# A change to a kernel

A Trainium2 kernel in raw Bass. Each change is traced through the code before it is run; then its result is given, and at the end why.

## The inputs

From the reference program:

~~~python
kernel_name = 'mk_early_fusion_embed_d1_tok_img768_r4_2b1ecd'
~~~

The reference program's inputs, by name, type and shape:

~~~text
x: float32 [64, 3, 224, 224]
x_txt: int32 [64, 32]
L0_tok_ln_gamma: float32 [3840]
L0_tok_ln_beta: float32 [3840]
L0_tok_W: float32 [3840, 192]
L0_tok_b: float32 [192]
L0_txt_tok_table: float32 [50257, 192]
L0_txt_pos_table: float32 [16, 192]
L0_txt_carry_W: float32 [192, 192]
L0_attn_Wqkv_w: float32 [576, 192]
L0_attn_Wqkv_b: float32 [576]
L0_attn_Wproj_w: float32 [192, 192]
L0_attn_Wproj_b: float32 [192]
L0_ffn_w1: float32 [768, 192]
L0_ffn_g1: float32 [192]
L0_ffn_w2: float32 [192, 768]
L0_ffn_g2: float32 [768]
~~~

## The kernel

This version passes the check below. Parts that the changes do not touch are left out, as marked.

~~~python
import itertools
import math
from contextlib import ExitStack
import concourse.bass as bass
from concourse import mybir
F32 = mybir.dt.float32
BF16 = mybir.dt.bfloat16
F16 = mybir.dt.float16
I32 = mybir.dt.int32
ALU = mybir.AluOpType
ACT = mybir.ActivationFunctionType
AX_X = mybir.AxisListType.X
IMAGES, CH, SIDE, PATCH = 64, 3, 224, 16
GRID = SIDE // PATCH
IMG_TOK, TXT_TOK, DIM = GRID * GRID, 32, 192
TOK = IMG_TOK + TXT_TOK
SHIFTS = 5
PATCH_DIM = PATCH * PATCH * SHIFTS * CH
HEADS, HD = 12, 16
HIDDEN = 4 * DIM
BASE = 16
ROWS_A = 8
TA = ROWS_A * GRID
TBI = IMG_TOK - TA
TB = TOK - TA
HALF = DIM // 2
GROUPS, PER = 3, 4
OFFS = PATCH // 2
LO, UP = CH * (PATCH + 2), 64
EDGE = CH * PATCH // OFFS
HI = UP + LO + EDGE
SK = TOK + TB
NCH = HIDDEN // 128
MAGIC16 = 1536.0
MAGIC32 = 12582912.0
NEG = -4.0e10
EPS_LN, EPS_RMS = 1e-5, 1e-6
LIMIT, ROWB, TEXT, V_SETUP = 23, 30, 33, 37
WIDE = HIDDEN + 4
EARLY = 4
RAW_ROWS = 112
N_W = HIDDEN * DIM
MULT = 2 * OFFS
C_F32 = 128 + 128 + MULT + 1
PAIR = 2
STEPS = HEADS // PAIR
Q_SPAN = 32768.0
C_SEL = GROUPS * TB
BLOCKS = 4
C_TRI = C_SEL + BLOCKS * TB
C_MASK = C_TRI + 96 + TB
DENS = GROUPS * TOK
SPREAD = 18
def build(nc, x, x_txt, tok_b, table, g1, g2, shift_w, gam_beta, q_w, carry_t, pos_t, pos_rows, proj_w, w1_t, w2_t,
          cf, cb, out):
    ctx = ExitStack()
    with ctx:
        def sb(name, shape, dt=F32):
            return ctx.enter_context(nc.sbuf_tensor(name, shape, dt))
        def sem(name):
            return ctx.enter_context(nc.semaphore(name))
# ... lines 62 to 72 left out
        low_rows = consts[:, 256 + MULT:C_F32]
        maskc = sb("maskc", [128, C_MASK], BF16)
        sel = maskc[:, 0:C_SEL].rearrange("p (g k) -> p g k", g=GROUPS)
        tri = maskc[:, C_SEL:C_TRI].rearrange("p (b k) -> p b k", b=BLOCKS)
        place = maskc[:, C_TRI:C_MASK]
        nmax = sb("nmax", [128, 2, 128], BF16)
        ident_b = sb("ident_b", [128, 128], BF16)
# ... lines 80 to 93 left out
        wp_pad = sb("wp_pad", [128, GROUPS, DIM])
# ... lines 95 to 105 left out
        den_rows = nc.dram_tensor("den_rows", (PER * SPREAD, DENS // SPREAD), F32, kind="Internal").ap()
        g1_b = sb("g1_b", [128, DIM])
        g2_b = sb("g2_b", [128, HIDDEN])
# ... lines 109 to 112 left out
        idx = sb("idx", [128, IMAGES * TXT_TOK // 128], I32)
# ... lines 114 to 117 left out
        def part(base, lo, n):
            return base[:, lo:lo + n]
        W_ALL = OFFS * DIM
# ... lines 121 to 135 left out
        posr = part(rden_f, 384, DIM)
        cb_f = part(probs[:, :, :, :].rearrange("p a b c -> p (a b c)"), IMAGES * TXT_TOK // 128 * DIM, C_MASK)
        probs_f = probs[:, :, :, :].rearrange("p a b c -> p (a b c)")
        N_G = IMAGES * TXT_TOK // 128
        gath = part(probs_f, 0, N_G * DIM).rearrange("p (g d) -> p g d", d=DIM)
        gel = part(probs_f, 0, 4 * WIDE).rearrange("p (b t d) -> p b t d", b=2, t=2)
        q2 = part(probs_f, 4 * WIDE, HIDDEN).bitcast(F16).rearrange("p (t d) -> p t d", t=2)
# ... lines 143 to 149 left out
        ps = ctx.enter_context(nc.psum_tensor("ps", [128, 8, 512], F32))
# ... lines 151 to 154 left out
        def bank16(b, n, dt):
            return ps[:, b, 0:n // 2].bitcast(dt)
        s_const = sem("constants_loaded")
        s_small = sem("small_weights_loaded")
        s_ffg = sem("projection_and_gains_loaded")
        s_gam = sem("gamma_and_beta_loaded")
        s_wsrc = [sem(f"patch_weights_loaded{i}") for i in range(SHIFTS)]
        s_ffw = sem("ffn_weights_loaded")
        s_abs = sem("ffn_weights_summed")
        s_beta = sem("beta_products_ready")
        s_weff = sem("patch_weights_ready")
        s_idx = sem("token_ids_loaded")
        s_gath = sem("text_rows_gathered")
        s_text = [sem(f"text_rows_placed{i}") for i in range(2)]
        s_late = sem("later_text_rows_ready")
        s_vset = sem("vector_setup_step")
        s_tset = sem("tensor_setup_step")
        s_pad = sem("pixels_cleared")
        s_x = [sem(f"pixels_loaded{i}") for i in range(2)]
        s_side = sem("side_pixels_ready")
        s_pix = sem("even_pixels_regrouped")
        s_odd = sem("odd_pixels_regrouped")
# ... lines 177 to 234 left out
        f_vc = sem("vector_chain_ffn")
        s_apart = {eng: sem(f"waits_apart_{name}") for eng, name in ((nc.vector, "vector"), (nc.gpsimd, "pool"), (nc.scalar, "scalar"))}
        block = ctx.enter_context(nc.Block())
        PAIRS = IMAGES // 2
        XDMA = 5
        ADDS = 3
        MXR = 3
        OCS = 2
        V_FRONT = 5
        SHIFT_ORDER = (0, 3, 4, 1, 2)
        N_SMALL = 5
        S1_ROUNDS = [(0, 0, 3), (1, 0, 2), (1, 2, 3)]
        def after(eng, s, value):
            if not (isinstance(value, int) and value <= 0):
                eng.wait_ge(s, value)
        def apart(eng):
            eng.sem_inc(s_apart[eng], 1)
        def hcols(n, tile):
            return bass.ds(n * (2 * DIM) + tile * DIM, DIM)
        @block.sync
        def _(sp):
            sp.dma_start(consts[:, :], cf).then_inc(s_const, 16)
            sp.dma_start(cb_f, cb).then_inc(s_const, 16)
            with nc.allow_non_contiguous_dma("token ids, once"):
                for k in range(4):
                    sp.dma_start(idx[32 * k:32 * k + 32, :],
                                 x_txt.rearrange("(g k) t -> k t g", k=4)[k]).then_inc(s_idx, 16)
            sp.dma_start(part(o_f, 0, 2 * SHIFTS * OFFS), gam_beta).then_inc(s_gam, 16)
            def load_shift(s):
                sp.dma_start(wraw[s].rearrange("p m d -> p (m d)"), shift_w[s]).then_inc(s_wsrc[s], 16)
            def load_pixels(n, par):
                base = UP * par
                buf = xpix[:, :].rearrange("p (h w) -> p h w", h=GRID)
                rows = x[bass.ds(n, 1)].rearrange("a c (h i) w -> (a c) i h w", i=PATCH)
                for c in range(CH):
                    sp.dma_start(buf[base + PATCH * c:base + PATCH * (c + 1), :, :], rows[c]).then_inc(s_x[par], 16)
                sp.dma_start(buf[base + 48:base + 51, 1:GRID, :],
                             rows[:, PATCH - 1, 0:GRID - 1, :]).then_inc(s_x[par], 16)
                sp.dma_start(buf[base + 51:base + 54, 0:GRID - 1, :],
                             rows[:, 0, 1:GRID, :]).then_inc(s_x[par], 16)
            def place_sides(m, par):
                sp.wait_ge(s_side, m + 1)
                for half, shift in ((0, 1), (1, 0)):
                    row = UP * half + LO
                    sp.dma_start(pix[row:row + EDGE, par, :, shift:IMG_TOK],
                                 side[UP * par:UP * par + CH * PATCH, half, 0:IMG_TOK - shift]).then_inc(s_place, 16)
            load_shift(SHIFT_ORDER[0])
            load_shift(SHIFT_ORDER[1])
            sp.dma_start(wqT[0:RAW_ROWS], q_w).then_inc(s_small, 16)
            sp.dma_start(carryT[0:HALF], carry_t).then_inc(s_small, 16)
            sp.dma_start(posTr[0:HALF], pos_t).then_inc(s_small, 16)
            sp.dma_start(posn, pos_rows).then_inc(s_small, 16)
            sp.dma_start(rowb[0:1, 0:DIM], tok_b.rearrange("(a d) -> a d", a=1)).then_inc(s_small, 16)
            sp.wait_ge(s_pad, 1)
            load_pixels(0, 0)
            for s in SHIFT_ORDER[2:]:
                load_shift(s)
            load_pixels(1, 1)
            sp.dma_start(wp_pad[:, :, :].rearrange("p g d -> p (g d)"), proj_w).then_inc(s_ffg, 16)
            sp.dma_start(g1_b[:, :], g1.partition_broadcast(128)).then_inc(s_ffg, 16)
            sp.dma_start(g2_b[:, :], g2.partition_broadcast(128)).then_inc(s_ffg, 16)
            def place_text(chunk, lo, hi):
                for k in range(4):
                    dst = h_all[TBI:TB, :].rearrange("p (g k t d) -> p g k t d", k=4, t=2, d=DIM)[:, lo:hi, k, 1, :]
                    sp.dma_start(dst, gath[32 * k:32 * k + 32, lo:hi, :]).then_inc(s_text[chunk], 16)
            def next_pixels(m, par):
                sp.wait_ge(s_pix, 2 * (m + 1))
                sp.wait_ge(s_odd, 2 * (m + 1))
                load_pixels(m + 2, par)
            def turn_denominators(n):
                sp.wait_ge(s_oc, OCS * (n + 1))
                sp.dma_start(den[:, :], o_sb[HD:128:32, :, :].rearrange("p g k -> p (g k)")
                             .rearrange("p (s k) -> p s k", s=SPREAD)).then_inc(s_den, 16)
                sp.wait_ge(s_rc, n + 1)
                sp.dma_start(den_rows, den_inv[:, :]).then_inc(s_row, 16)
                sp.wait_ge(s_row, 16 * (n + 1))
                after(sp, s_at, n)
                for j in range(PER):
                    src = den_rows[SPREAD * j:SPREAD * (j + 1), :].rearrange("s k -> (s k)")
                    sp.dma_start(rden[32 * j:32 * j + 32, :, :].rearrange("p g k -> p (g k)"),
                                 src.partition_broadcast(32)).then_inc(s_sh, 16)
            place_sides(0, 0)
            next_pixels(0, 0)
            place_sides(1, 1)
            sp.wait_ge(s_vset, TEXT)
            place_text(0, 0, EARLY)
            place_sides(2, 0)
            next_pixels(1, 1)
            sp.wait_ge(s_late, 1)
            place_text(1, EARLY, N_G)
            place_sides(3, 1)
            next_pixels(2, 0)
            def step_images(n, par, place=True, load=True):
                turn_denominators(n)
                if place:
                    place_sides(n + 4, par)
                if load:
                    next_pixels(n + 3, 1 - par)
# ... lines 333 to 345 left out
            with sp.Fori(0, IMAGES) as n:
                sp.wait_ge(f_y, n + 1)
                for tile, (lo, hi) in enumerate(((0, TA), (TA, TOK))):
                    sp.dma_start(out[bass.ds(n, 1), lo:hi, :].rearrange("a t d -> (a t) d"),
                                 y[0:hi - lo, tile, :]).then_inc(f_out, 16)
            sp.wait_ge(f_out, 32 * IMAGES)
        @block.gpsimd
        def _(pool):
            for clear in (xpix[:, :], side[:, :, :], pix[:, :, :, :]):
                nc.gpsimd.memset(clear, 0.0).then_inc(s_pad, 1)
            pool.wait_ge(s_idx, 64)
            for g in range(N_G):
                nc.gpsimd.indirect_dma_start(out=gath[:, g, :], out_offset=None, in_=table,
                                             in_offset=bass.IndirectOffsetOnAxis(ap=idx[:, g:g + 1], axis=0)
                                             ).then_inc(s_gath, 16)
            def sides(m, par, count):
                pool.wait_ge(s_x[par], 16 * XDMA * count)
                after(pool, s_place, 32 * m)
                rows = slice(UP * par, UP * par + CH * PATCH)
                pixels = xpix[rows, :].rearrange("p (h w) -> p h w", h=GRID)[:, :, PATCH - 1:SIDE - 1]
                apart(pool)
                nc.gpsimd.tensor_copy(side[rows, :, :].rearrange("p s (h w) -> p s h w", h=GRID)[:, :, :, 0:GRID - 1],
                                      pixels.rearrange("p h (w e) -> p e h w", e=PATCH)[:, 0:2]).then_inc(s_side, 1)
                pool.wait_ge(s_side, m + 1)
            def add_squares(m):
                pool.wait_ge(s_sq, m + 1)
                after(pool, s_stat, m)
                for k, (out_, a, b) in enumerate(((xsq[0:HI, 0:4, :], xsq[0:HI, 0:4, :], xsq[0:HI, 4:8, :]),
                                                  (xsq[0:HI, 0:2, :], xsq[0:HI, 0:2, :], xsq[0:HI, 2:4, :]),
                                                  (ssq_sb[0:HI, :], xsq[0:HI, 0, :], xsq[0:HI, 1, :]))):
                    nc.gpsimd.tensor_tensor(out_, a, b, ALU.add).then_inc(s_ssq, 1)
                    pool.wait_ge(s_ssq, ADDS * m + k + 1)
            def patch_roots(m):
                pool.wait_ge(s_fvar, m + 1)
                nc.gpsimd.tensor_tensor(front_st[:, 8:10], front_st[:, 6:8], expo[:, 0:2],
                                        ALU.pow).then_inc(s_frstd, 1)
            def norm_roots(m):
                pool.wait_ge(s_lvar, m + 1)
                nc.gpsimd.tensor_tensor(ln_st[:, 18:20], ln_st[:, 16:18], expo[:, 0:2],
                                        ALU.pow).then_inc(s_lrstd, 1)
            def row_roots(m):
                pool.wait_ge(s_rsq, 2 * m + 2)
                after(pool, s_rms, m)
                apart(pool)
                nc.gpsimd.tensor_scalar(ln_st[:, 32:34], row_ssq[:, :], (1.0 + EPS_RMS) / DIM, EPS_LN * EPS_RMS,
                                        ALU.mult, ALU.add).then_inc(s_var2, 1)
                pool.wait_ge(s_var2, m + 1)
                nc.gpsimd.tensor_tensor(roots[:, bass.ds(m * 4, 2)], ln_st[:, 32:34], expo[:, 0:2],
                                        ALU.pow).then_inc(s_rms, 1)
            zero = pool.to_reg(0.0)
            def clear_later(n, g):
                for e in range(2):
                    pool.wait_ge(s_p, STEPS * n + 2 * g + e + 1)
                    apart(pool)
                    both = probs[0:TB, g, 2 * e:2 * e + 2, 0:2 * TB].rearrange("p j (a k) -> p j a k", a=2)
                    nc.gpsimd.affine_select(both, both, [[0, 2], [0, 2], [1, TB]], ALU.is_ge, zero, base=0,
                                            channel_multiplier=-1).then_inc(s_causal, 1)
            pool.wait_ge(s_pad, 3)
            pool.wait_ge(s_gath, 16 * N_G)
            sides(0, 0, 1)
            sides(1, 1, 1)
            add_squares(0)
            def step_images(n, par, coming, prev=True, old=True, newer=True, newest=True):
                if newer:
                    patch_roots(n + 2)
                if prev:
                    row_roots(n - 2)
                if old:
                    clear_later(n, 0)
                if old:
                    clear_later(n, 1)
                if newer:
                    norm_roots(n + 2)
                if old:
                    clear_later(n, 2)
                if newest:
                    add_squares(n + 3)
                if coming is not None:
                    sides(n + 4, par, coming)
# ... lines 425 to 427 left out
            step_images(1, 1, 3, prev=False)
            with pool.Fori(1, PAIRS - 2) as t:
                for par in range(2):
                    step_images(2 * t + par, par, t + 3)
# ... lines 432 to 436 left out
            def ffn_step(i, b, mid=True):
                if mid:
                    pool.wait_ge(f_ssq, 2 * i)
                    nc.gpsimd.tensor_tensor(roots[:, bass.ds(i * 4 + 6, 2)], gel_sum[:, 1 - b, :], expo[:, 0:2],
                                            ALU.pow).then_inc(f_r1, 1)
                if not (isinstance(i, int) and (i < 0 or i >= IMAGES)):
                    after(pool, f_q2, i - 1)
                    for tile, P in enumerate((TA, TB)):
                        pool.wait_ge(f_g, 2 * i + tile + 1)
                        if tile == 0:
                            if mid:
                                pool.wait_ge(f_r1, i)
                        else:
                            pool.wait_ge(f_v2, 2 * i + 1)
                        for lo in range(0, HIDDEN, HIDDEN // 4):
                            cols = slice(lo, lo + HIDDEN // 4)
                            last = nc.gpsimd.tensor_tensor(v2[0:P, b, tile, cols], gel[0:P, b, tile, cols],
                                                           g2_b[0:P, cols], ALU.mult)
                        last.then_inc(f_v2, 1)
                    pool.wait_ge(f_v2, 2 * i + 2)
            ffn_step(0, 0, mid=False)
            ffn_step(1, 1)
            ffn_step(2, 0)
            ffn_step(3, 1)
            row_roots(IMAGES - 1)
            with pool.Fori(2, PAIRS - 1) as t:
                for b in range(2):
                    ffn_step(2 * t + b, b)
# ... lines 465 to 468 left out
        def _(dve):
            V = nc.vector
            steps = [0]
            def step(ins):
                steps[0] += 1
                ins.then_inc(s_vset, 1)
                dve.wait_ge(s_vset, steps[0])
# ... lines 476 to 480 left out
            step(V.memset(ff_st[:, :, 49:56:2], 1e-5))
            step(V.memset(mean2[:, :], 1.0))
            step(V.memset(row_ssq[:, :], 1.0))
            step(V.memset(roots[:, :], 1.0))
            step(V.memset(gel_sum[:, :, :], 1.0))
            step(V.memset(xnT[HALF:HALF + 1, :, :], 1.0))
            step(V.memset(vaug[:, :, :, :], 1.0))
            step(V.memset(colsum[:, :], 0.0))
            step(V.memset(nmax[:, :, :], 0.0))
            dve.wait_ge(s_const, 32)
            step(V.tensor_copy(maskc[:, :], cb_f))
            step(V.tensor_copy(ident_b[:, :], ident))
            step(V.tensor_copy(ident_h[:, :], ident))
            step(V.tensor_copy(w_eff[:, :, DIM:DIM + 1], mult.unsqueeze(2)))
            step(V.tensor_copy(fold[:, :], consts[:, 128:128 + PER * HD]))
            dve.wait_ge(s_gam, 16)
            def add_shift(s):
                dve.wait_ge(s_wsrc[s], 16)
                for m in range(OFFS):
                    acc = w_eff[0:HI, m, 0:DIM]
                    if s == SHIFT_ORDER[0]:
                        last = V.tensor_scalar(acc, wraw[s][0:HI, m, :], gam_s[0:HI, s, m:m + 1], None, ALU.mult)
                    else:
                        last = V.scalar_tensor_tensor(acc, wraw[s][0:HI, m, :], gam_s[0:HI, s, m:m + 1], acc,
                                                      ALU.mult, ALU.add)
                step(last)
# ... lines 507 to 511 left out
            step(V.tensor_scalar(colsum[0:HALF, 2:3], colsum[0:HALF, 2:3], 14.0, None, ALU.mult))
            assert steps[0] == LIMIT, steps[0]
            dve.wait_ge(s_x[0], 16 * XDMA)
            dve.wait_ge(s_pad, 3)
            V.tensor_copy(pix[UP:UP + LO, 0, :, :],
                          xpix[0:LO, :].rearrange("p (t m e) -> p e m t", m=8, e=2)[:, 1]).then_inc(s_odd, 2)
            dve.wait_ge(s_tset, 1)
            step(V.tensor_scalar(isw[:, 8:9], ps[:, 7, 2:3], 1.0, None, ALU.max))
            step(V.reciprocal(isw[:, 9:10], isw[:, 8:9]))
            step(V.tensor_scalar(isw[:, 6:7], isw[:, 9:10], Q_SPAN, 64.0, ALU.mult, ALU.min))
            for s in SHIFT_ORDER[2:]:
                add_shift(s)
            dve.sem_inc(s_weff, 1)
            dve.wait_ge(s_beta, 1)
            step(V.tensor_tensor(rowb[0:1, 0:DIM], ps[0:1, 5, 256:256 + DIM], rowb[0:1, 0:DIM], ALU.add))
            assert steps[0] == ROWB, steps[0]
            step(V.reciprocal(isw[:, 8:9], isw[:, 6:7]))
            dve.wait_ge(s_tset, 2)
            step(V.tensor_tensor(posr, ps[:, 4, 0:DIM], posn, ALU.add))
            dve.wait_ge(s_gath, 16 * N_G)
            step(V.tensor_tensor(gath[:, 0:EARLY, :], gath[:, 0:EARLY, :],
                                 posr.unsqueeze(1).to_broadcast([128, EARLY, DIM]), ALU.add))
            assert steps[0] == TEXT, steps[0]
            step(V.scalar_tensor_tensor(isw[:, 7:8], isw[:, 8:9], 0.25, isw[:, 8:9], ALU.mult, ALU.mult))
            for c in range(2):
                last = V.tensor_scalar(wq_pad[0:HALF + 1, c].rearrange("p g (j e d) -> p (g j) e d", j=PER, e=2),
                                       wqT[0:HALF + 1, c, :].rearrange("p (h d) -> p h d", d=HD).unsqueeze(2)
                                       .to_broadcast([HALF + 1, HEADS, 2, HD]), isw[0:HALF + 1, 6:7], None, ALU.mult)
            step(last)
# ... lines 541 to 543 left out
            step(V.tensor_copy(bw[:, :], ps[:, 5, 0:DIM]))
            assert steps[0] == V_SETUP, steps[0]
            def ffn_weights():
                dve.wait_ge(s_tset, 5)
                step(V.tensor_scalar(isw[:, 0:2], ps[:, 0, 480:482], 1.0 / N_W, 1e-5, ALU.mult, ALU.max))
                step(V.reciprocal(isw[:, 2:4], isw[:, 0:2]))
                step(V.tensor_scalar(isw[:, 4:6], isw[:, 0:2], 1.0 / 127.0, None, ALU.mult))
                for k in range(2):
                    step(V.tensor_copy(w_step[:, 2 * k:2 * k + 2], isw[:, 4 + k:5 + k].to_broadcast([128, 2])))
            def scale_weights(src, P, n, k):
                step(V.tensor_scalar(wrnd[0:P, 0:n], src, isw[0:P, k:k + 1], 1.0, ALU.mult, ALU.min))
            def round_weights(P, n, dst):
                step(V.tensor_scalar(wrnd[0:P, 0:n], wrnd[0:P, 0:n], -1.0, MAGIC32, ALU.max, ALU.add))
                step(V.tensor_scalar(dst[0:P].rearrange("p k d -> p (k d)"), wrnd[0:P, 0:n], MAGIC32, None,
                                     ALU.subtract))
            def ffn_first_scaled():
                ffn_weights()
                scale_weights(w1n, HALF, 2 * HIDDEN, 2)
            links = [0, None]
            def link(ins):
                links[0] += 1
                ins.then_inc(s_vc, 1)
                dve.wait_ge(s_vc, links[1] + links[0])
# ... lines 567 to 609 left out
            def split_queries(m, b):
                dve.wait_ge(s_q, m + 1)
                V.scalar_tensor_tensor(q_mix[b][:, :, :], q_hi[b][:, :, :], low_rows, ps_q, ALU.mult,
                                       ALU.add).then_inc(s_mix, 1)
                V.tensor_tensor(q_lo[b][:, :, :], ps_q, q_hi[b][:, :, :], ALU.subtract).then_inc(s_lo, 1)
            def maxima(n, r):
                t, g0, g1 = S1_ROUNDS[r]
                k = (TA, TOK)[t]
                if r == 0:
                    after(dve, s_mt, n)
                dve.wait_ge(s_s1, MXR * n + r + 1)
                dst = nmax[0:TB, t, :].rearrange("p (j s) -> p j s", j=PER)[:, :, g0:g1]
                src = ps[0:TB, 4:4 + PER, 0:(g1 - g0) * k].rearrange("p b (g k) -> p b g k", k=k)
                V.tensor_reduce(dst, src, AX_X, ALU.max, negate=True).then_inc(s_mx, 1)
            def invert(n):
                dve.wait_ge(s_den, 16 * (n + 1))
                V.reciprocal(den_inv[:, :], den[:, :]).then_inc(s_rc, 1)
            def normalise(n):
                dve.wait_ge(s_sh, 16 * PER * (n + 1))
                after(dve, s_z, n)
                V.tensor_tensor(aT[:, :, :], o_sb[:, :, :], rden[:, :, :], ALU.mult).then_inc(s_at, 1)
            def regroup_odd(m, par, count):
                dve.wait_ge(s_x[par], 16 * XDMA * count)
                dve.wait_ge(s_sq, m - 1)
                rows = slice(UP * par, UP * par + LO)
                apart(dve)
                V.tensor_copy(pix[UP:UP + LO, par, :, :],
                              xpix[rows, :].rearrange("p (t m e) -> p e m t", m=8, e=2)[:, 1]).then_inc(s_odd, 2)
            def add_attention(n):
                dve.wait_ge(s_z, n + 1)
                for tile, P in enumerate((TA, TB)):
                    rows = h_all[0:P, hcols(n, tile)]
                    last = V.tensor_tensor(rows, ps[0:P, 1, tile * 256:tile * 256 + DIM], rows, ALU.add)
                last.then_inc(s_h2, 1)
            def step_images(n, b, coming, prev=True, old=True, new=True, newer=True, added=None):
                def weigh():
                    if prev:
                        normalise(n - 1)
                def split():
                    if new:
                        split_queries(n + 1, b)
                def add():
                    if prev:
                        add_attention(n - 1)
                if newer:
                    links[:] = [0, (n + 2) * V_FRONT]
                    front(n + 2, weigh, split, add)
                else:
                    weigh()
                    split()
                    add()
                if added is not None:
                    added()
                if new:
                    maxima(n + 1, 0)
                if new:
                    maxima(n + 1, 1)
                if old:
                    invert(n)
                if new:
                    maxima(n + 1, 2)
                if coming is not None:
                    regroup_odd(n + 4, 1 - b, coming)
            dve.wait_ge(s_x[1], 16 * XDMA)
            V.tensor_copy(pix[UP:UP + LO, 1, :, :],
                          xpix[UP:UP + LO, :].rearrange("p (t m e) -> p e m t", m=8, e=2)[:, 1]).then_inc(s_odd, 2)
            dve.wait_ge(s_text[0], 64)
            step_images(-2, 1, 2, prev=False, old=False, new=False)
            V.tensor_tensor(gath[:, EARLY:N_G, :], gath[:, EARLY:N_G, :],
                            posr.unsqueeze(1).to_broadcast([128, N_G - EARLY, DIM]), ALU.add).then_inc(s_late, 1)
            step_images(-1, 0, 2, prev=False, old=False)
            dve.wait_ge(s_text[1], 64)
            step_images(0, 1, 3, prev=False)
            step_images(1, 0, 3)
            with dve.Fori(1, PAIRS - 2) as t:
                for par in range(2):
                    step_images(2 * t + par, 1 - par, t + 3)
            step_images(IMAGES - 4, 1, None)
# ... lines 688 to 693 left out
            F_LINKS = 5
            flinks = [0, None]
            def flink(ins):
                flinks[0] += 1
                ins.then_inc(f_vc, 1)
                dve.wait_ge(f_vc, flinks[1] + flinks[0])
            def copy_rows_turned(m):
                dve.wait_ge(f_t1, m + 1)
                after(dve, f_m1, 2 * m)
                V.tensor_scalar(q1T[0:HALF].rearrange("p t c k -> p (t c k)"), bank16(0, 4 * TB, F16)[0:HALF, :],
                                -MAGIC16, None, ALU.add).then_inc(f_t1s, 1)
            def weigh_steps(i, b):
                after(dve, f_g, 2 * i)
                V.tensor_tensor(ff_st[:, b, 40:44], ff_st[:, b, 28:32], w_step[:, :], ALU.mult).then_inc(f_step, 1)
            def ffn_step(i, b, new=True, mid=True, last_=True, turned=True, steps_=True, between=None, skipped=0):
                m, j, st = i + 1, i - 1, ff_st[:, b, :]
                flinks[:] = [0, (i + 1) * F_LINKS - skipped]
                if new:
                    after(dve, f_q1, m - 1)
                    for tile, P in enumerate((TA, TB)):
                        ins = V.scalar_tensor_tensor(v1[0:P, b, tile, :], h_all[0:P, hcols(m, tile)],
                                                     mean2[0:P, bass.ds(m * 2 + tile, 1)], g1_b[0:P, :],
                                                     ALU.add, ALU.mult)
                    flinks[0] += 1
# ... lines 718 to 787 left out
        def _(act):
            A = nc.scalar.activation
            def regroup_even(m, par, count, tile):
                act.wait_ge(s_x[par], 16 * XDMA * count)
                lo, P = ((0, TA), (TA, TBI))[tile]
                if tile == 0:
                    after(act, s_front, m - 1)
                    after(act, s_sq, m - 1)
                pixels = xpix[UP * par:UP * par + LO, :].rearrange("p (t m e) -> p e m t", m=8, e=2)[:, 0]
                A(pix[0:LO, par, :, lo:lo + P], pixels[:, :, lo:lo + P], ACT.Copy).then_inc(s_pix, 1)
            def edge_squares(m, par):
                act.wait_ge(s_pix, 2 * (m + 1))
                act.wait_ge(s_odd, 2 * (m + 1))
                act.wait_ge(s_place, 32 * (m + 1))
                after(act, s_ssq, ADDS * m)
                for o in (0, OFFS - 1):
                    A(xsq[0:HI, o, :], pix[0:HI, par, o, :], ACT.Square, scale=mult_root[0:HI, o:o + 1])
            def inner_squares(m, par):
                A(xsq[0:HI, 1:OFFS - 1, :], pix[0:HI, par, 1:OFFS - 1, :], ACT.Square,
                  scale=mult_root[0:HI, 1:2]).then_inc(s_sq, 1)
            def exps(n, g):
                act.wait_ge(s_s2, GROUPS * n + g + 1)
                after(act, s_o, GROUPS * n)
                for e in range(2):
                    A(probs[0:TB, g, 2 * e:2 * e + 2, :], ps[0:TB, 4 + 2 * e:6 + 2 * e, 0:SK], ACT.Exp,
                      scale=isw[0:TB, 7:8]).then_inc(s_p, 1)
            def copy_turned(m):
                act.wait_ge(s_xt, m + 1)
                after(act, s_qp, m)
                A(xnT[0:HALF, :, :], ps[0:HALF, 1, 0:2 * TOK].rearrange("p (c k) -> p c k", c=2),
                  ACT.Copy).then_inc(s_xts, 1)
            def copy_attended(n, lo, hi):
                act.wait_ge(s_o, GROUPS * n + hi)
                after(act, s_at, n)
                A(o_sb[:, lo:hi, :], ps_o[:, lo:hi, :], ACT.Copy).then_inc(s_oc, 1)
            def high_queries(m, b):
                act.wait_ge(s_qp, m + 1)
                A(q_hi[b][:, :, :], ps_q, ACT.Copy).then_inc(s_q, 1)
            def copy_values(m):
                act.wait_ge(s_vp, m + 1)
                after(act, s_o, GROUPS * m)
                A(vaug[0:TB, :, :, 0:HD],
                  ps[0:TB, 1, :].rearrange("p (t d) -> p t d", t=2)[:, :, 0:DIM]
                  .rearrange("p t (h d) -> p t h d", d=HD), ACT.Copy, scale=isw[0:TB, 8:9]).then_inc(s_v, 1)
            def copy_maxima(m):
                act.wait_ge(s_mt, m + 1)
                after(act, s_s2, GROUPS * m)
                A(aux[:, :], bank16(1, SK, BF16), ACT.Copy).then_inc(s_aux, 1)
            def row_means(n):
                act.wait_ge(s_h2, n + 1)
                after(act, s_rsq, 2 * n)
                apart(act)
                for tile, P in enumerate((TA, TB)):
                    A(spare[0:P, tile, :], h_all[0:P, hcols(n, tile)], ACT.Copy, scale=-1.0 / DIM,
                      accum_out=mean2[0:P, bass.ds(n * 2 + tile, 1)]).then_inc(s_mean2, 1)
            def row_squares(n):
                after(act, s_var2, n)
                for tile, P in enumerate((TA, TB)):
                    act.wait_ge(s_mean2, 2 * n + tile + 1)
                    apart(act)
                    A(spare[0:P, tile, :], h_all[0:P, hcols(n, tile)], ACT.Square,
                      bias=mean2[0:P, bass.ds(n * 2 + tile, 1)],
                      accum_out=row_ssq[0:P, tile:tile + 1]).then_inc(s_rsq, 1)
            def step_images(n, b, par, coming, prev=True, old=True, new=True, newer=True, newest=True, then=None):
                if old:
                    exps(n, 0)
                if then is not None:
                    then()
                if new:
                    high_queries(n + 1, b)
                if old:
                    exps(n, 1)
                    exps(n, 2)
                if old:
                    copy_attended(n, 0, 2)
                if newest:
                    edge_squares(n + 3, par)
                if prev:
                    row_means(n - 1)
                if old:
                    copy_attended(n, 2, 3)
                if newer:
                    copy_turned(n + 2)
                if newest:
                    inner_squares(n + 3, par)
                if new:
                    copy_values(n + 1)
                if coming is not None:
                    regroup_even(n + 4, 1 - par, coming, 0)
                if prev:
                    row_squares(n - 1)
                if new:
                    copy_maxima(n + 1)
                if coming is not None:
                    regroup_even(n + 4, 1 - par, coming, 1)
            act.wait_ge(s_const, 32)
            act.wait_ge(s_pad, 3)
            for tile in range(2):
                regroup_even(0, 0, 1, tile)
            edge_squares(0, 0)
            inner_squares(0, 0)
            for tile in range(2):
                regroup_even(1, 1, 1, tile)
            act.wait_ge(s_vset, V_SETUP)
            step_images(-2, 1, 1, 2, prev=False, old=False, new=False)
            step_images(-1, 0, 0, 2, prev=False, old=False)
# ... lines 894 to 901 left out
            def weight_sums():
                act.wait_ge(s_ffw, 32)
                act.wait_ge(s_ssq, ADDS * IMAGES)
                A(wrnd[0:HALF, 0:2 * HIDDEN], w1n, ACT.Abs, accum_out=colsum[0:HALF, 0:1]).then_inc(s_abs, 1)
                act.wait_ge(s_abs, 1)
                A(wrnd[:, 0:NCH * DIM], w2n, ACT.Abs, accum_out=colsum[:, 1:2]).then_inc(s_abs, 1)
# ... lines 908 to 912 left out
            def quantise(i, b, tile):
                if tile == 0:
                    act.wait_ge(f_sc, i + 2)
                    after(act, f_t2, i - 1)
                ins = A(q2[0:TB, tile, :], v2[0:TB, 1 - b, tile, :], ACT.Copy, bias=MAGIC16,
                        scale=ff_st[0:TB, b, 38 + tile:39 + tile])
                if tile == 1:
                    ins.then_inc(f_q2, 1)
# ... lines 921 to 959 left out
        def _(pe):
            MM, TR = nc.tensor.matmul, nc.tensor.transpose
            def patches(m, par, first, end):
                if first == 0:
                    pe.wait_ge(s_pix, 2 * (m + 1))
                    pe.wait_ge(s_odd, 2 * (m + 1))
                    pe.wait_ge(s_place, 32 * (m + 1))
                    after(pe, s_tokrd, m)
                for i in range(first, end):
                    tile, o = i // OFFS, i % OFFS
                    lo, P = ((0, TA), (TA, TBI))[tile]
                    last = MM(ps_tok[tile][0:P, :], pix[0:HI, par, o, lo:lo + P], w_eff[0:HI, o, :],
                              start=(o == 0), stop=(o == OFFS - 1))
                if end == 2 * OFFS:
                    last.then_inc(s_front, 1)
            def beta_products(s):
                pe.wait_ge(s_wsrc[s], 16)
                for m in range(OFFS):
                    last = MM(ps[0:1, 5, 256:256 + DIM], beta_s[0:HI, s, m:m + 1], wraw[s][0:HI, m, :],
                              start=(s == SHIFT_ORDER[0] and m == 0), stop=(s == SHIFT_ORDER[-1] and m == OFFS - 1))
                return last
            pe.wait_ge(s_gam, 16)
            beta_products(SHIFT_ORDER[0])
            beta_products(SHIFT_ORDER[1])
            pe.wait_ge(s_vset, LIMIT)
            MM(ps[:, 7, 2:3], ones[:, :], colsum[:, 2:3], start=True, stop=True).then_inc(s_tset, 1)
            for c in range(2):
# ... lines 987 to 990 left out
            last.then_inc(s_beta, 1)
            pe.wait_ge(s_weff, 1)
            for m in range(OFFS):
                last = MM(ps[:, 2, 0:DIM], ones[0:HI, :], w_eff[0:HI, m, 0:DIM], start=(m == 0), stop=(m == OFFS - 1))
            last.then_inc(s_tset, 1)
            pe.wait_ge(s_vset, ROWB)
            MM(ps[:, 5, 0:DIM], ones[0:1, :], rowb[0:1, 0:DIM], start=True, stop=True).then_inc(s_tset, 1)
            patches(0, 0, 0, 2 * OFFS)
            pe.wait_ge(s_vset, V_SETUP)
            pe.wait_ge(s_ffg, 48)
            def square_turn(m):
                pe.wait_ge(s_ssq, ADDS * (m + 1))
                for tile, (lo, P) in enumerate(((0, TA), (TA, TBI))):
                    last = MM(ps_stat[0:P, tile:tile + 1], ssq_sb[0:HI, lo:lo + P], ones[0:HI, 0:1],
                              start=True, stop=True)
                last.then_inc(s_stat, 1)
            def turn(n):
                pe.wait_ge(s_xn, n + 1)
                after(pe, s_h2, n - 2)
                for c in range(2):
                    for tile, P in enumerate((TA, TB)):
                        lo = c * TOK + tile * TA
                        last = TR(ps[0:HALF, 1, lo:lo + P], xn[0:P, tile, c * HALF:(c + 1) * HALF], ident[0:P, 0:P])
                last.then_inc(s_xt, 1)
            def queries(n):
                pe.wait_ge(s_xts, n + 1)
                after(pe, s_oc, OCS * (n - 1))
                for g in range(GROUPS):
                    for c in range(2):
                        K = HALF + 1 - c
                        last = MM(ps_q[:, g, :], wq_pad[0:K, c, g, :],
                                  xnT[0:K, c, :], start=(c == 0), stop=(c == 1))
                last.then_inc(s_qp, 1)
            def token_values(n, b, newer):
                pe.wait_ge(s_mix, n + 1)
                if newer:
                    pe.wait_ge(s_xts, n + 2)
                else:
                    pe.wait_ge(s_h2, n - 1)
                for tile, lo in enumerate((0, TA)):
                    for g in range(GROUPS):
                        at = tile * 256 + g * PER * HD
                        last = MM(ps[0:TB, 1, at:at + PER * HD], q_mix[b][:, g, lo:lo + TB], fold[:, :],
                                  start=True, stop=True)
                last.then_inc(s_vp, 1)
            def score_round(n, b, r):
                t, g0, g1 = S1_ROUNDS[r]
                if r == 0:
                    pe.wait_ge(s_mix, n + 1)
                    after(pe, s_p, STEPS * n)
                else:
                    pe.wait_ge(s_mx, MXR * n + r)
                lo, hi, k, first = (0, TB, TA, 0) if t == 0 else (TA, TOK, TOK, TA)
                out_ = [ps[0:TB, 4 + j, 0:(g1 - g0) * k].rearrange("p (g k) -> p g k", k=k) for j in range(PER)]
                for b_ in range(BLOCKS):
                    lead = 32 * b_
# ... lines 1047 to 1057 left out
            def turn_maxima(n):
                pe.wait_ge(s_mx, MXR * (n + 1))
                pe.wait_ge(s_v, n + 1)
                dst = bank16(1, SK, BF16)
                for lo, P, t in ((0, TB, 1), (TB, TA, 0), (TOK, TB, 1)):
                    last = TR(dst[:, lo:lo + P], nmax[0:P, t, :], ident_b[0:P, 0:P])
                last.then_inc(s_mt, 1)
# ... lines 1065 to 1082 left out
            def values(n, g, new):
                pe.wait_ge(s_causal, STEPS * n + 2 * g + 2)
                if g == 0 and new:
                    pe.wait_ge(s_lo, n + 2)
                for tile, (lo, K, at, end) in enumerate(((0, TA, TB, SK), (TA, TB, 0, TB))):
                    for j in range(PER):
                        last = MM(ps_o[32 * j:32 * j + 32, g, lo:TOK], vaug[0:K, tile, PER * g + j, :],
                                  probs[0:K, g, j, at:end], start=(tile == 0), stop=(tile == 1),
                                  skip_group_check=True)
                last.then_inc(s_o, 1)
            def project(n):
                pe.wait_ge(s_at, n + 1)
                for tile, (lo, P) in enumerate(((0, TA), (TA, TB))):
                    for g in range(GROUPS):
                        last = MM(ps[0:P, 1, tile * 256:tile * 256 + DIM], aT[:, g, lo:lo + P], wp_pad[:, g, :],
                                  start=(g == 0), stop=(g == GROUPS - 1))
                last.then_inc(s_z, 1)
            P1, P2, P3, P4 = 3, 4, 9, 13
            def step_images(n, b, par, count, prev=True, old=True, new=True, newer=True, newest=True, sums=False,
                            late=False):
                def part_of_patches(first, end):
                    if newest:
                        patches(n + 3, par, first, end)
                if old:
                    scores(n, 1 - b, 0)
                if newer:
                    square_turn(n + 2)
                if new:
                    queries(n + 1)
                if old:
                    scores(n, 1 - b, 1)
                if sums:
                    pe.wait_ge(s_abs, 2)
                    pe.wait_ge(s_tokrd, IMAGES)
                    MM(ps[:, 0, 480:482], ones[:, :], colsum[:, 0:2], start=True, stop=True).then_inc(s_tset, 1)
                if prev and not late:
                    project(n - 1)
                if old:
                    scores(n, 1 - b, 2)
                    values(n, 0, new)
                    values(n, 1, new)
                if prev and late:
                    project(n - 1)
                part_of_patches(0, P1)
                if new:
                    score_round(n + 1, b, 0)
                if old:
                    values(n, 2, new)
                if newer:
                    turn(n + 2)
                part_of_patches(P1, P2)
                if new:
                    score_round(n + 1, b, 1)
                    token_values(n + 1, b, newer)
                part_of_patches(P2, P3)
                if new:
                    score_round(n + 1, b, 2)
                part_of_patches(P3, P4)
                if new:
                    turn_maxima(n + 1)
                part_of_patches(P4, 2 * OFFS)
            step_images(-2, 1, 1, 1, prev=False, old=False, new=False)
            step_images(-1, 0, 0, 2, prev=False, old=False)
            step_images(0, 1, 1, 2, prev=False)
            step_images(1, 0, 0, 3)
            with pe.Fori(1, PAIRS - 2) as t:
                for par in range(2):
                    step_images(2 * t + par, 1 - par, 1 - par, t + 2 + par)
            step_images(IMAGES - 4, 1, 1, PAIRS)
            step_images(IMAGES - 3, 0, 0, None, newest=False)
            step_images(IMAGES - 2, 1, 1, None, newer=False, newest=False, sums=True)
            step_images(IMAGES - 1, 0, 0, None, new=False, newer=False, newest=False, late=True)
            def turn_first(n):
                pe.wait_ge(f_q1, n + 1)
                after(pe, f_t1s, n)
                dst = bank16(0, 4 * TB, F16).rearrange("p (t c k) -> p t c k", t=2, c=2)
                for tile in range(2):
                    for c in range(2):
                        last = TR(dst[0:HALF, tile, c, :], q1[0:TB, tile, c * HALF:(c + 1) * HALF],
                                  ident_h[0:TB, 0:TB])
                last.then_inc(f_t1, 1)
            def ffn_first(n):
                pe.wait_ge(f_t1s, n + 1)
                for tile, P in enumerate((TA, TB)):
                    if tile == 0:
                        after(pe, f_g, 2 * n)
                    for half in range(2):
                        for c in range(2):
                            last = MM(ps[0:P, 2 + 2 * tile + half, 0:HIDDEN // 2], q1T[0:HALF, tile, c, 0:P],
                                      w1t[0:HALF, c, half * (HIDDEN // 2):(half + 1) * (HIDDEN // 2)],
                                      start=(c == 0), stop=(c == 1))
                    last.then_inc(f_m1, 1)
            def turn_second(n):
                pe.wait_ge(f_q2, n + 1)
                after(pe, f_t2s, n)
                for tile in range(2):
                    dst = bank16(6 + tile, NCH * TB, F16).rearrange("p (c k) -> p c k", c=NCH)
                    for c in range(NCH):
                        last = TR(dst[:, c, :], q2[0:TB, tile, 128 * c:128 * c + 128], ident_h[0:TB, 0:TB])
                last.then_inc(f_t2, 1)
            def ffn_second(n):
                pe.wait_ge(f_t2s, n + 1)
                after(pe, f_y, n)
                for tile, P in enumerate((TA, TB)):
                    for c in range(NCH):
                        last = MM(ps[0:P, 1, tile * 256:tile * 256 + DIM], q2T[:, tile, c, 0:P], w2t[:, c, :],
                                  start=(c == 0), stop=(c == NCH - 1))
                last.then_inc(f_m2, 1)
            def ffn_step(i, new=True, mid=True, added=None):
                if new:
                    turn_first(i + 1)
                if mid:
                    turn_second(i - 1)
                if new:
                    ffn_first(i + 1)
                if added is not None:
                    pe.wait_ge(s_h2, added)
                if mid:
                    ffn_second(i - 1)
# ... lines 1202 to 1215 left out
def shape_constants():
# ... lines 1217 to 1237 left out
    cb = np.zeros((128, C_MASK), np.float32)
# ... lines 1239 to 1244 left out
    cb[:, C_SEL:C_TRI] = np.tile(ahead.reshape(BLOCKS, 32, TB).transpose(1, 0, 2).reshape(32, BLOCKS * TB), (BLOCKS, 1))
# ... lines 1246 to 1266 left out
    def turned(w, n):
        return w.T.reshape(-1, n, w.shape[0]).transpose(1, 0, 2)
# ... lines 1269 to 1272 left out
    proj_w = np.zeros((PER, 32, GROUPS, DIM), np.float32)
    proj_w[:, 0:HD] = proj.T.reshape(GROUPS, PER, HD, DIM).transpose(1, 2, 0, 3)
    proj_w[0, HD, 0] = given["L0_attn_Wproj_b"]
# ... lines 1276 to 1288 left out
_INS = ['x', 'x_txt', 'L0_tok_b', 'L0_txt_tok_table', 'L0_ffn_g1', 'L0_ffn_g2']
def kernel(**inputs):
# ... lines 1291 to 1295 left out
    for name in _INS:
        a = np.ascontiguousarray(inputs[name])
        arrays["in_" + name] = a
        args.append(nc.dram_tensor("in_" + name, a.shape, mybir.dt.from_np(a.dtype), kind="ExternalInput").ap())
    cf, cb = shape_constants()
    for name, a in [*lay_out(inputs).items(), ("const_f", cf), ("const_b", cb)]:
        arrays[name] = a
        args.append(nc.dram_tensor(name, a.shape, F32, kind="ExternalInput").ap())
    args.append(nc.dram_tensor("out_0", (IMAGES, TOK, DIM), F32, kind="ExternalOutput").ap())
# ... lines 1305 to 1308 left out
~~~

## The check

Each version is built for the chip and then run in the instruction-level simulator with its race detector on. The run must end, and the outputs must be finite and agree with the reference within bounds. A version can fail by a data race, a semaphore race, a deadlock, NaN or inf, wrong values, a read of memory that it has not written, or a refusal by the build. The simulator fills memory that was never written with NaN and refuses most reads of bytes that still belong to an earlier tile.

## Change 1, to the kernel above

~~~diff
--- before.py
+++ after.py
@@ -35,7 +35,7 @@
 MAGIC32 = 12582912.0
 NEG = -4.0e10
 EPS_LN, EPS_RMS = 1e-5, 1e-6
-LIMIT, ROWB, TEXT, V_SETUP = 23, 30, 33, 37
+LIMIT, ROWB, TEXT, V_SETUP = 22, 30, 33, 37
 WIDE = HIDDEN + 4
 EARLY = 4
 RAW_ROWS = 112
@@ -164,7 +164,8 @@
         s_beta = sem("beta_products_ready")
         s_weff = sem("patch_weights_ready")
         s_idx = sem("token_ids_loaded")
-        s_gath = sem("text_rows_gathered")
+        s_gath = [sem(f"text_rows_gathered{i}") for i in range(2)]
+        s_mask = sem("masks_loaded")
         s_text = [sem(f"text_rows_placed{i}") for i in range(2)]
         s_late = sem("later_text_rows_ready")
         s_vset = sem("vector_setup_step")
@@ -254,7 +255,6 @@
         @block.sync
         def _(sp):
             sp.dma_start(consts[:, :], cf).then_inc(s_const, 16)
-            sp.dma_start(cb_f, cb).then_inc(s_const, 16)
             with nc.allow_non_contiguous_dma("token ids, once"):
                 for k in range(4):
                     sp.dma_start(idx[32 * k:32 * k + 32, :],
@@ -289,10 +289,8 @@
             load_pixels(0, 0)
             for s in SHIFT_ORDER[2:]:
                 load_shift(s)
+            sp.dma_start(cb_f, cb).then_inc(s_mask, 16)
             load_pixels(1, 1)
-            sp.dma_start(wp_pad[:, :, :].rearrange("p g d -> p (g d)"), proj_w).then_inc(s_ffg, 16)
-            sp.dma_start(g1_b[:, :], g1.partition_broadcast(128)).then_inc(s_ffg, 16)
-            sp.dma_start(g2_b[:, :], g2.partition_broadcast(128)).then_inc(s_ffg, 16)
             def place_text(chunk, lo, hi):
                 for k in range(4):
                     dst = h_all[TBI:TB, :].rearrange("p (g k t d) -> p g k t d", k=4, t=2, d=DIM)[:, lo:hi, k, 1, :]
@@ -318,6 +316,9 @@
             place_sides(1, 1)
             sp.wait_ge(s_vset, TEXT)
             place_text(0, 0, EARLY)
+            sp.dma_start(wp_pad[:, :, :].rearrange("p g d -> p (g d)"), proj_w).then_inc(s_ffg, 16)
+            sp.dma_start(g1_b[:, :], g1.partition_broadcast(128)).then_inc(s_ffg, 16)
+            sp.dma_start(g2_b[:, :], g2.partition_broadcast(128)).then_inc(s_ffg, 16)
             place_sides(2, 0)
             next_pixels(1, 1)
             sp.wait_ge(s_late, 1)
@@ -354,10 +355,12 @@
             for clear in (xpix[:, :], side[:, :, :], pix[:, :, :, :]):
                 nc.gpsimd.memset(clear, 0.0).then_inc(s_pad, 1)
             pool.wait_ge(s_idx, 64)
-            for g in range(N_G):
-                nc.gpsimd.indirect_dma_start(out=gath[:, g, :], out_offset=None, in_=table,
-                                             in_offset=bass.IndirectOffsetOnAxis(ap=idx[:, g:g + 1], axis=0)
-                                             ).then_inc(s_gath, 16)
+            def gather(lo, hi):
+                for g in range(lo, hi):
+                    nc.gpsimd.indirect_dma_start(out=gath[:, g, :], out_offset=None, in_=table,
+                                                 in_offset=bass.IndirectOffsetOnAxis(ap=idx[:, g:g + 1], axis=0)
+                                                 ).then_inc(s_gath[0 if g < EARLY else 1], 16)
+            gather(0, EARLY)
             def sides(m, par, count):
                 pool.wait_ge(s_x[par], 16 * XDMA * count)
                 after(pool, s_place, 32 * m)
@@ -401,10 +404,13 @@
                     nc.gpsimd.affine_select(both, both, [[0, 2], [0, 2], [1, TB]], ALU.is_ge, zero, base=0,
                                             channel_multiplier=-1).then_inc(s_causal, 1)
             pool.wait_ge(s_pad, 3)
-            pool.wait_ge(s_gath, 16 * N_G)
             sides(0, 0, 1)
+            gather(EARLY, 2 * EARLY)
+            add_squares(0)
             sides(1, 1, 1)
-            add_squares(0)
+            gather(2 * EARLY, N_G)
+            pool.wait_ge(s_gath[0], 16 * EARLY)
+            pool.wait_ge(s_gath[1], 16 * (N_G - EARLY))
             def step_images(n, par, coming, prev=True, old=True, newer=True, newest=True):
                 if newer:
                     patch_roots(n + 2)
@@ -487,8 +493,7 @@
             step(V.memset(vaug[:, :, :, :], 1.0))
             step(V.memset(colsum[:, :], 0.0))
             step(V.memset(nmax[:, :, :], 0.0))
-            dve.wait_ge(s_const, 32)
-            step(V.tensor_copy(maskc[:, :], cb_f))
+            dve.wait_ge(s_const, 16)
             step(V.tensor_copy(ident_b[:, :], ident))
             step(V.tensor_copy(ident_h[:, :], ident))
             step(V.tensor_copy(w_eff[:, :, DIM:DIM + 1], mult.unsqueeze(2)))
@@ -522,13 +527,15 @@
             for s in SHIFT_ORDER[2:]:
                 add_shift(s)
             dve.sem_inc(s_weff, 1)
+            dve.wait_ge(s_mask, 16)
+            step(V.tensor_copy(maskc[:, :], cb_f))
             dve.wait_ge(s_beta, 1)
             step(V.tensor_tensor(rowb[0:1, 0:DIM], ps[0:1, 5, 256:256 + DIM], rowb[0:1, 0:DIM], ALU.add))
             assert steps[0] == ROWB, steps[0]
             step(V.reciprocal(isw[:, 8:9], isw[:, 6:7]))
             dve.wait_ge(s_tset, 2)
             step(V.tensor_tensor(posr, ps[:, 4, 0:DIM], posn, ALU.add))
-            dve.wait_ge(s_gath, 16 * N_G)
+            dve.wait_ge(s_gath[0], 16 * EARLY)
             step(V.tensor_tensor(gath[:, 0:EARLY, :], gath[:, 0:EARLY, :],
                                  posr.unsqueeze(1).to_broadcast([128, EARLY, DIM]), ALU.add))
             assert steps[0] == TEXT, steps[0]
@@ -675,6 +682,7 @@
                           xpix[UP:UP + LO, :].rearrange("p (t m e) -> p e m t", m=8, e=2)[:, 1]).then_inc(s_odd, 2)
             dve.wait_ge(s_text[0], 64)
             step_images(-2, 1, 2, prev=False, old=False, new=False)
+            dve.wait_ge(s_gath[1], 16 * (N_G - EARLY))
             V.tensor_tensor(gath[:, EARLY:N_G, :], gath[:, EARLY:N_G, :],
                             posr.unsqueeze(1).to_broadcast([128, N_G - EARLY, DIM]), ALU.add).then_inc(s_late, 1)
             step_images(-1, 0, 2, prev=False, old=False)
@@ -880,7 +888,7 @@
                     copy_maxima(n + 1)
                 if coming is not None:
                     regroup_even(n + 4, 1 - par, coming, 1)
-            act.wait_ge(s_const, 32)
+            act.wait_ge(s_const, 16)
             act.wait_ge(s_pad, 3)
             for tile in range(2):
                 regroup_even(0, 0, 1, tile)
~~~

### Trace

1. The hunks, in order.
 - `LIMIT` goes from 23 to 22; ROWB, TEXT and V_SETUP stay.
 - `s_gath` becomes a list of two, and `s_mask` is new.
 - On sync, the `cb_f` load moves from second place to after the late weight shifts and counts on `s_mask`.
 - The three `s_ffg` loads (`wp_pad`, `g1_b`, `g2_b`) move behind `place_text(0, 0, EARLY)`.
 - On Pool, the 16 gathers are cut into 0..3, 4..7 and 8..15. The full wait moves from before `sides(0, 0, 1)` to before the steps, and `add_squares(0)` now precedes `sides(1, 1, 1)`.
 - On Vector, the constants wait becomes 16 and the `maskc` copy moves behind `s_weff`. The text wait becomes `s_gath[0]` at 64, and a wait on `s_gath[1]` at 192 precedes the late addition.
 - On Scalar, the constants wait becomes 16.

2. Step counts. One step leaves the part before `assert steps[0] == LIMIT`, so 23 becomes 22. After it come three `isw` steps (25), three `add_shift` calls (28), the `maskc` copy (29) and the `rowb` addition (30 = ROWB). The old chain was 23, 26, 29, 30. The reciprocal gives 31, `posr` 32 and the early text 33 = TEXT. V_SETUP stays 37. TensorE waits for `LIMIT`, whose 22nd step is still the scaling of `colsum[0:HALF, 2:3]`, the operand of its next matmul. All asserts agree.

3. Does any reader of `s_const` still count on 32? Only `cf` increments it now, by 16. Vector and Scalar both wait for 16, the full increment of one DMA. The Trainium skill's page on DMA says that only the full 16 means all data landed. `ident`, `mult` and the fold source are cut from `consts`, so those copies are covered.

4. Who writes `maskc`, and before which read? Its views are `sel`, `tri` and `place`. The writer is step 29, after `dve.wait_ge(s_mask, 16)`. The bodies that use the views are partly left out (`score_round`, `scores`), but on TensorE they run only from `step_images`, after `pe.wait_ge(s_vset, V_SETUP)` at 37. Scalar also waits for V_SETUP before its steps. The mask is complete for both.

5. Where does `cb_f` land? N_G = 64*32/128 = 16, so `gath` covers elements 0..3071 of `probs_f`. TB = 228 - 112 = 116, and C_MASK = 348 + 464 + 96 + 116 = 1024, so `cb_f` is 3072..4095. A row of `probs` is 3*4*344 = 4128. The late load and the gathers are disjoint, so they may be in flight together. The first `exps` that overwrites this region runs on Scalar at n = 0, after V_SETUP, and so after the copy has read `cb_f`. That write-after-read is closed.

6. Can `s_mask` block? Sync issues the load after `s_pad` 1 and the shift loads, with no Vector event before it. Vector increments `s_weff` before waiting on the mask, so TensorE goes on to `s_tset` 3. The wait resolves.

7. Gather counts. `gather(0, 4)` gives 4*16 = 64 on `s_gath[0]`. `gather(4, 8)` and `gather(8, 16)` give 12*16 = 192 on `s_gath[1]`. Each wait equals the total of its semaphore, so no completion of another DMA can fill it early. Vector's early addition touches groups 0..3 only; the late addition touches 4..15 behind 192. `place_text(1, ...)` follows `s_late`. `idx` is covered by the earlier `s_idx` wait at 64.

8. Was the removed Pool wait guarding another access? Between its old and new places Pool writes `side`, `xsq` and `ssq_sb`, and reads `xpix`, behind `s_x` and `s_sq`. None of these is a `gath` row. The first Pool compute write to `probs` is `clear_later(0, 0)`, after both moved waits. The visible chain to Scalar's overwrite of `probs` at n = 0: Vector waits `s_text[1]` at 64 before its `step_images(0, ...)`, as before, and each text placement reads `gath` after the gather wait for its own groups. Of the late rows, `maxima(0)` precedes that wait on Vector, so could `exps(0, 0)` start while placement still reads?

9. That chain runs through `s_s2`, whose TensorE code in `scores` is left out; its inner order is not guessed at. The relation between placement reads and `exps` is unchanged by the diff: `s_late` still precedes `step_images(-1, ...)` on Vector, and `maxima(0)` follows it. Thus every gather is finished before any score of image 0 can have its maxima. The moved writes themselves are therefore ordered before `exps`.

10. Does the new Pool order close a cycle? `add_squares(0)` needs `s_sq` 1. Scalar's squares need `s_pix` 2, `s_odd` 2 and `s_place` 32. `s_pix` comes from Scalar itself; `s_odd` comes from Vector after step 22, from pixels and `s_pad`. `s_place` comes from `place_sides(0, 0)`, which needs only `s_side` 1, given by `sides(0, 0, 1)` before the squares. Then `sides(1, 1, 1)` has `s_x[1]` 80 from `load_pixels(1, 1)` and `s_place` 32. It gives `s_side` 2, on which sync's `place_sides(1, 1)` waits. No cycle.

11. Pixel reuse: `load_pixels(2, 0)` follows `s_side` 1, `s_pix` 2 and `s_odd` 2, so image 0's three readers are done. `load_pixels(3, 1)` follows `s_side` 2 and both regroup counts at 4. `sides(1, 1, 1)` is later in time but still gated here. Pool's first wait on `s_x[0]` at 80 has passed before image 2's loads can count.

12. Do the late `s_ffg` loads deadlock? They sit behind TEXT (33). Reaching 33 needs `s_mask`, `s_beta`, `s_tset` 2 and `s_gath[0]`. TensorE supplies beta and `s_tset` before its `s_ffg` wait. In between, `patches(0, ...)` needs `s_place` 32, given before TEXT on sync. TensorE then meets 48. The first `wp_pad` matmul and the FFN readers of `g1_b` and `g2_b` come through TensorE work after that wait; `front` and part of the FFN are left out. V_SETUP's visible inputs are not among these three tensors.

13. Does Vector's wait on `s_gath[1]` hang? Its preceding `step_images(-2, ...)` needs Pool's `patch_roots(0)` and `norm_roots(0)`, which come after Pool's own gather waits. Pool's route there needs image 0 squares and image 1 pixels, both available before Vector enters that step. The gathers are issued independently of it.

14. Legality: the moved operations keep their engines and operands, the indirect loads stay on GpSimd, and two semaphores are added. `gather` writes each group exactly once.

15. Forecast: no fault found. The riskiest new access is the late `cb_f` load into `probs`, read by the moved mask copy; `dve.wait_ge(s_mask, 16)` closes the read and V_SETUP closes the overwrite. The remaining doubt is in left-out lines that may use the old counts.

Verdict before the run: it passes the check (chance of passing: 88 in 100).

### Result

The version failed with a data race.

~~~text
RaceCondition: Serialization hazard (Pool instruction with Q7 core 4 reading SBUF partitions 64-79 then Pool instruction with Q7 core 0 reading SBUF partitions 64-79): the earlier instruction completes at semaphore $114 >= 64 and engine Pool has only waited for $114 >= 0 when the current instruction issues; two Q7 cores both reading, or both writing, the same 16 SBUF partitions at the same time can corrupt data and hang the Pool engine (seen on trn2 hardware). Make the Pool engine wait for the earlier instruction's completion before it issues the current one.
Earlier instruction:
I-391 :  PL DMACopy out=[dt.float32@probs_set+576:[[4128, 128], [1, 192]]] in=[dt.float32@in_L0_txt_tok_table_set:[[192, 50257], [1, 192]], dt.int32@idx_set+3:[[16, 128], [1, 1]], R[Pool_last_index_389]] queue=qPoolDynamic mode=Copy oob_is_err=True cce_op=AluOpType.bypass single_packet=False ant_dge_precooked=False  update:S[text_rows_gathered0]+=16
Current instruction:
I-419 :  PL TensorCopy out=[dt.float32@side_set+25088:[[392, 48], [14, 28], [1, 13]]] in=[dt.float32@xpix_set+200719:[[3136, 48], [1, 2], [224, 14], [16, 13]]]  update:S[side_pixels_ready]++1
~~~

## Trying a fix

I-391 is gather 3 (`idx_set+3`); it completes at `s_gath[0]` 64, and its operands start at partition 0, so Q7 core 4 reads partitions 64-79. I-419 is the copy in `sides(1, 1, 1)`: `xpix_set+200719` is 64*3136 + 15, so it starts at partition 64 and core 0 reads 64-79. Pool has waited for 0. The change set this off by moving `pool.wait_ge(s_gath, 16 * N_G)` from before both `sides` calls to after them. Gathers 4..7 are equally open. `sides(0, 0, 1)` and `add_squares(0)` start at partition 0, so their cores match; gathers 8..15 follow the wait on `s_side`. A repair must complete gathers 0..7 before `sides(1, 1, 1)`. Waiting directly before that call keeps the gathers split, with `sides(0, 0, 1)` and `add_squares(0)` ahead of the waits.

~~~diff
--- before.py
+++ after.py
@@ -408,7 +408,8 @@
             gather(EARLY, 2 * EARLY)
             add_squares(0)
+            pool.wait_ge(s_gath[0], 16 * EARLY)
+            pool.wait_ge(s_gath[1], 16 * EARLY)
             sides(1, 1, 1)
             gather(2 * EARLY, N_G)
-            pool.wait_ge(s_gath[0], 16 * EARLY)
             pool.wait_ge(s_gath[1], 16 * (N_G - EARLY))
             def step_images(n, par, coming, prev=True, old=True, newer=True, newest=True):
~~~

Both waits at 64 cover gathers 0..7, so cores 0 to 2 of the shifted copy meet no open gather. Gathers 8..15 are issued after the wait on `s_gath[1]`, so they cannot fill its 64 early, and the totals stay 64 and 192. The gathers need only `idx`, already loaded, so no cycle closes. The remaining risk is a hidden second fault in the moved mask or gain loads, whose left-out readers cannot be checked. Chance of passing: 86 in 100.

The patched version passed the check.

The pass confirms that with both waits before `sides(1, 1, 1)` the check finds no race and the run ends with right values; the patched version was not run on a chip. The patch cures the fault. It gives up the overlap of gathers 0..7 with that copy and keeps the rest of the change. No run tested the second wait alone. Completing gathers 4..7 first was not the only repair, though the try says it must be done: issued after `sides(1, 1, 1)`, whose last wait on `s_side` covers the copy, they would be clear of it too, as gathers 8..15 are.

## Why change 1 failed

The deciding rule comes from the message: two Q7 cores must not both read, or both write, the same 16 partitions at once. Before the change, `pool.wait_ge(s_gath, 16 * N_G)` stood ahead of both `sides` calls, so no gather was in flight beside a copy that starts at partition 64.

A chip may be at risk too: the message records corruption and Pool hangs on trn2 hardware when two Q7 cores read the same partitions at the same time. This version was not run on one.

The trace in hindsight. Step 8 went wrong. It asked whether the removed Pool wait was "guarding another access" and answered "None of these is a `gath` row." That assumed the wait protected only the gathered data. Its list of what Pool does between the old and the new place also left out gathers 4..15, which are now issued there. The gathers also read `idx[:, g:g + 1]` on Pool's own cores, and `rows = slice(UP * par, UP * par + CH * PATCH)` starts at partition 64 for `par` 1. Those two lines were enough to show the clash.

Step 14 checked engines and operands but never set the moved gathers beside their new Pool neighbours. Step 15 then named the late `cb_f` load as the riskiest access and left its doubt to the left-out lines, while the fault lay in printed Pool lines.

Step 9 answered less than step 8 had asked: it showed that gathers end before `exps`, not that placement reads do. That point stayed open; the patched version leaves that part as it was, and the simulator accepted it.

The counts in steps 2, 5 and 7 hold on recount.

To carry over. When a wait between Pool's indirect DMAs and its compute instructions is moved or removed, compare the partitions each Q7 core touches, counted from each compute operand's start partition, as well as the bytes the DMA writes. Two Pool instructions need a completion wait or an explicit drain between them when different Q7 cores would both read, or both write, the same 16 partitions. Here the full-partition index reads and the copy's source, which starts at partition 64, were such a pair.
